# A change to a kernel

A Trainium2 kernel in Tile. Each change is traced through the code before it is run; then its result is given, and at the end why.

## The inputs

From the reference program:

~~~python
kernel_name = 'mk_gnn_preln_d1_gnn_r8_e6f850'
def setup_inputs(seed: int=0):
    np.random.seed(seed)
    _w = jnp.asarray
    def _rec_inputs():
        import jax
        import jax.numpy as jnp
        _gk = jax.random.key(seed)
        x = -0.000202 + 1 * jax.random.normal(jax.random.fold_in(_gk, 1), (12500, 128), jnp.float32)
        _s = jax.random.randint(jax.random.fold_in(_gk, 2), (200000,), 0, 12500, jnp.int32)
        _d = jax.random.randint(jax.random.fold_in(_gk, 3), (200000,), 0, 12500, jnp.int32)
        _loop = jnp.arange(12500, dtype=jnp.int32)
        src = jnp.concatenate([_s, _d, _loop])
        dst = jnp.concatenate([_d, _s, _loop])
        _o = jnp.argsort(dst, stable=True)
        src = src[_o]
        dst = dst[_o]
        edge_attr_20 = -8.62073e-06 + 0.999901 * jax.random.normal(jax.random.fold_in(_gk, 12), (412500, 20), jnp.float32)
        edge_weight = jax.random.uniform(jax.random.fold_in(_gk, 13), (412500,), jnp.float32, 0.0, 0.999999)
        return (x, src, dst, edge_attr_20, edge_weight)
    x, src, dst, edge_attr_20, edge_weight = _rec_inputs()
    def _L0_gnn_setup():
        import jax, jax.numpy as jnp
        import numpy as np
        N_ATOMS = 6250
        N_EDGES = 200000
        N_ATOM_BASIS = 128
        N_RBF = 20
        N_FILTERS = 128
        LOG2 = 0.6931471805599453
        def ssp(x):
            return jax.nn.softplus(x) - LOG2
        key = jax.random.key(seed)
        ks = jax.random.split(key, 16)
        x = jax.random.normal(ks[0], (N_ATOMS, N_ATOM_BASIS), dtype=jnp.float32)
        f_ij = jax.random.normal(ks[1], (N_EDGES, N_RBF), dtype=jnp.float32)
        rcut_ij = jax.random.uniform(ks[2], (N_EDGES,), dtype=jnp.float32)
        idx_i = jnp.sort(jax.random.randint(ks[3], (N_EDGES,), 0, N_ATOMS))
        idx_j = jax.random.randint(ks[4], (N_EDGES,), 0, N_ATOMS)
        s = lambda fi: 1.0 / np.sqrt(fi)
        W_in2f = jax.random.normal(ks[5], (N_ATOM_BASIS, N_FILTERS), dtype=jnp.float32) * s(N_ATOM_BASIS)
        W_f1 = jax.random.normal(ks[6], (N_RBF, N_FILTERS), dtype=jnp.float32) * s(N_RBF)
        b_f1 = jnp.zeros((N_FILTERS,), dtype=jnp.float32)
        W_f2 = jax.random.normal(ks[7], (N_FILTERS, N_FILTERS), dtype=jnp.float32) * s(N_FILTERS)
        b_f2 = jnp.zeros((N_FILTERS,), dtype=jnp.float32)
        W_o1 = jax.random.normal(ks[8], (N_FILTERS, N_ATOM_BASIS), dtype=jnp.float32) * s(N_FILTERS)
        b_o1 = jnp.zeros((N_ATOM_BASIS,), dtype=jnp.float32)
        W_o2 = jax.random.normal(ks[9], (N_ATOM_BASIS, N_ATOM_BASIS), dtype=jnp.float32) * s(N_ATOM_BASIS)
        b_o2 = jnp.zeros((N_ATOM_BASIS,), dtype=jnp.float32)
        return {'x': x, 'f_ij': f_ij, 'rcut_ij': rcut_ij, 'idx_i': idx_i, 'idx_j': idx_j, 'W_in2f': W_in2f, 'W_f1': W_f1, 'b_f1': b_f1, 'W_f2': W_f2, 'b_f2': b_f2, 'W_o1': W_o1, 'b_o1': b_o1, 'W_o2': W_o2, 'b_o2': b_o2}
    _L0_gnn_all = _L0_gnn_setup()
    _L0_gnn_in = {k: v for k, v in _L0_gnn_all.items() if k in ('W_in2f', 'W_f1', 'b_f1', 'W_f2', 'b_f2', 'W_o1', 'b_o1', 'W_o2', 'b_o2')}
    del _L0_gnn_all
    return {'x': x, 'src': src, 'dst': dst, 'edge_attr_20': edge_attr_20, 'edge_weight': edge_weight, 'L0_gnn_W_in2f': _L0_gnn_in['W_in2f'], 'L0_gnn_W_f1': _L0_gnn_in['W_f1'], 'L0_gnn_b_f1': _L0_gnn_in['b_f1'], 'L0_gnn_W_f2': _L0_gnn_in['W_f2'], 'L0_gnn_b_f2': _L0_gnn_in['b_f2'], 'L0_gnn_W_o1': _L0_gnn_in['W_o1'], 'L0_gnn_b_o1': _L0_gnn_in['b_o1'], 'L0_gnn_W_o2': _L0_gnn_in['W_o2'], 'L0_gnn_b_o2': _L0_gnn_in['b_o2']}
~~~

## The kernel

This version passes the check below. Parts that the changes do not touch are left out, as marked.

~~~python
from contextlib import ExitStack
import concourse.bass as bass
import concourse.tile as tile
from concourse import mybir
from concourse.ap import dram_disjoint_views
from concourse.masks import make_identity
from concourse._compat import with_exitstack
F32 = mybir.dt.float32
BF16 = mybir.dt.bfloat16
F16 = mybir.dt.float16
I32 = mybir.dt.int32
AF = mybir.ActivationFunctionType
ALU = mybir.AluOpType
PSUM = bass.MemoryType.PSUM
P = 128
TG = 16
CH = 512
NCHUNK = TG * P // CH
QT = CH // P
SEGS = (88, 40, 30, 14, 14, 8, 8)
XK = 300
RW = P + 1
VIEWS = 16
BG = 8
ZR = 8
ZN = 1
WR = 32
UT = 6
# ... lines 29 to 34 stand in the diff
@with_exitstack
def gnn_kernel(
    ctx: ExitStack,
    tc: tile.TileContext,
    x: bass.AP,
    src_t: bass.AP,
    dst_t: bass.AP,
    dst_c: bass.AP,
# ... lines 43 to 55 left out
):
    nc = tc.nc
    N, D = x.shape
    NG, _, RBF, _ = f_t.shape
    NT = NG * TG
    assert D == P and src_t.shape == (P, NT)
    NTILE = ceil_div(N, P)
    SUMT = ceil_div(N + P, P)
# ... lines 64 to 70 stand in the diff
    class Segment:
        def __init__(self, k):
            self.g0 = sum(SEGS[:k])
            self.c0 = self.g0 * NCHUNK
            self.c1 = min((self.g0 + SEGS[k]) * NCHUNK, NCH)
            own = [c * CH * N // n_edges for c in (self.c0, self.c1)]
# ... lines 77 to 93 left out
    def sbuf(name, shape, dtype=F32):
        return const.tile(shape, dtype, name=name)
    def spread(t, n):
        return t[:, None, :].to_broadcast([t.shape[0], n, P])
    QN = QT * P
    NQ = ceil_div(N, QN)
    NC = NG * NCHUNK
    NPART = ceil_div(NC, P)
    WP = 3 * WR
# ... lines 103 to 107 left out
    for c in range(NC):
        n = c * CH * N // n_edges
        table_of.append(0 if n < QN - NEAR - P else min(n // QN, NQ - 1) + 1)
    ident = sbuf("ident", [P, P])
    eps = sbuf("eps", [P, 1])
    half = sbuf("half", [P, 1])
    win, wf1, wf2, wo1, wo2 = (sbuf(n, [P, P]) for n in ("win", "wf1", "wf2", "wo1", "wo2"))
# ... lines 115 to 120 stand in the diff
    ones = sbuf("ones", [P, 1])
    flag = sbuf("flag", [1, 1], I32)
    after = sbuf("after", [P, P], F16)
    rest_of = sbuf("rest_of", [P, P], F16)
    turn = sbuf("turn", [P, NCHUNK, QT])
    places = sbuf("places", [P, P])
    bf12 = sbuf("bf12", [P, P])
    zero = sbuf("zero", [P, ZR * RW])
    bad = sbuf("bad", [1, NFLAG])
    none = sbuf("none", [P, 3 * P], BF16)
    h3 = tc.dram_tile([NTILE * P, 3 * P], BF16, name="h3")
    h3_t = [tc.dram_tile([r, 3 * P], BF16, name=f"h3_{i}") for i, (_, r) in enumerate(tables)]
    rel_d = tc.dram_tile([NC, CH], BF16, name="rel_d")
    sums = tc.dram_tile([SUMT * P, P], F32, name="sums")
    segs = [Segment(k) for k in range(len(SEGS))]
    ln = ctx.enter_context(tc.tile_pool(name="ln", bufs=2))
    state = ctx.enter_context(tc.tile_pool(name="state", bufs=1))
    early_room = state.tile([P, NTILE * P], F32, name="early_room", tag="agg")
    parts_c = [(c0, min(P, NC - c0)) for c0 in range(0, NC, P)]
    dc = [early_room[:, k * CH:(k + 1) * CH].bitcast(I32) for k in range(NPART)]
# ... lines 141 to 146 stand in the diff
        return early_room[0:1, rows_at + k * NC:rows_at + (k + 1) * NC]
    first = early_row(0).bitcast(I32)
    base, last_w, strays, kept_in = (early_row(k) for k in range(1, 5))
    def load_x(q):
# ... lines 151 to 163 stand in the diff
    def bounds(i, engine):
        h = heads[i]
        c0 = h.start
        while c0 < h.stop:
            t = table_of[c0]
            c1 = next((c for c in range(c0, h.stop) if table_of[c] != t), h.stop)
            engine.memset(base[:, c0:c1], float(tables[t][0]))
            engine.memset(last_w[:, c0:c1], float(tables[t][1] - WR))
            c0 = c1
            yield
    def shift(i):
        h = heads[i]
        nc.vector.tensor_sub(strays[:, h], first[:, h], base[:, h])
        nc.vector.tensor_scalar(kept_in[:, h], strays[:, h], 0.0, None, op0=ALU.max)
        nc.vector.tensor_tensor(kept_in[:, h], kept_in[:, h], last_w[:, h], op=ALU.min)
        nc.vector.tensor_copy(shifts[i], kept_in[:, h])
        nc.vector.tensor_tensor(strays[:, h], strays[:, h], kept_in[:, h], op=ALU.not_equal)
        nc.vector.tensor_reduce(bad[:, NFLAG - 1 - i:NFLAG - i], strays[:, h],
                                axis=mybir.AxisListType.X, op=ALU.max)
    def part_load(k):
        c0, n = parts_c[k]
        nc.sync.dma_start(dc[k][:n, :], dst_c[c0:c0 + n, :])
    def relative(k):
        n = parts_c[k][1]
        d0 = ln.tile([P, 1], F32, name="d0")
        nc.vector.tensor_copy(d0[:n, :], dc[k][:n, 0:1])
        nc.vector.tensor_scalar(rel[:n, k, :], dc[k][:n, :], d0[:n, :], None, op0=ALU.subtract)
    def rel_store(k):
        c0, n = parts_c[k]
        nc.sync.dma_start(rel_d[c0:c0 + n, :], rel[:n, k, :])
    def ranges(psum):
        ends = ln.tile([P, 2, NPART], F32, name="ends", bufs=1)
        for i, op in enumerate((ALU.max, ALU.min)):
            for k in range(NPART):
                nc.vector.tensor_reduce(ends[:, i, k:k + 1], rel[:, k, :],
                                        axis=mybir.AxisListType.X, op=op)
                yield
        nc.vector.tensor_scalar(ends[:, 0, :], ends[:, 0, :], float(WR), None, op0=ALU.is_ge)
        nc.vector.tensor_scalar(ends[:, 1, :], ends[:, 1, :], 0.0, None, op0=ALU.is_lt)
        while quads:
            yield
        worst = ln.tile([P, 1], F32, name="worst_rel", bufs=1)
        nc.vector.tensor_reduce(worst, ends, axis=mybir.AxisListType.XY, op=ALU.max)
        nbad = psum.tile([P, QT, P], F32, name="nbad", tag="acc")[:1, 0, :1]
# ... lines 208 to 228 stand in the diff
        nc.gpsimd.affine_select(out=after, in_=after, compare_op=ALU.is_ge, fill=0.0, base=-1,
                                pattern=[[1, P]], channel_multiplier=-1)
        nc.gpsimd.memset(zero, 0.0)
        nc.gpsimd.memset(before, 1.0)
        nc.gpsimd.affine_select(out=before, in_=before, compare_op=ALU.is_ge, fill=0.0, base=-1,
                                pattern=[[-1, P]], channel_multiplier=1)
        nc.gpsimd.iota(spare, pattern=[[1, 1]], base=N, channel_multiplier=1,
                       allow_small_or_imprecise_dtypes=True)
# ... lines 237 to 239 left out
        nc.vector.memset(rel[:, NPART - 1, :], 0.0)
# ... lines 241 to 243 left out
            nc.vector.memset(turn[:, :, t:t + 1], -1.0 if t % 2 else 1.0)
        nc.vector.tensor_scalar(prow_i, prow_i, 7, None, op0=ALU.logical_shift_right)
        nc.vector.tensor_copy(prow, prow_i)
        nc.vector.scalar_tensor_tensor(after, ident, BIG, after, op0=ALU.mult, op1=ALU.add)
# ... lines 248 to 254 stand in the diff
        nc.sync.dma_start(wo1, w_o1)
        nc.sync.dma_start(wo2, w_o2)
        nc.sync.dma_start(bo1, b_o1[:, None])
        nc.sync.dma_start(bo2, b_o2[None, :].to_broadcast([P, P]))
    def late_biases(psum):
        nc.vector.tensor_scalar(nbo1, bo1, -1.0, None, op0=ALU.mult)
        b12 = psum.tile([P, QT, P], F32, name="b12_out", tag="acc")[:, 0, :]
        nc.tensor.matmul(b12, bo1.to_broadcast([P, P]), wo2, start=True, stop=True)
# ... lines 263 to 329 stand in the diff
        nc.scalar.activation(r, z, AF.Relu, bias=bias)
    def softplus_end(a, r):
        softplus_logs(a)
        nc.vector.tensor_add(r, r, a)
    def softplus_logs(a):
        nc.scalar.activation(a, a, AF.Exp, scale=-1.0)
        nc.scalar.activation(a, a, AF.Ln, bias=half, scale=0.5)
    def x_pieces(t0, n):
        n0 = t0 * P
        full = min(n, N // P - t0)
# ... lines 340 to 347 left out
        for p, cs, rows in pieces:
            nc.sync.dma_start(xo[:p, cs, :], x[rows, :].rearrange("(c p) f -> p c f", p=p))
    def x_bias(xo, pieces):
        for p, cs, rows in pieces:
            xi = xo[:p, cs, :]
            nc.vector.tensor_add(xi, xi, spread(bo2[:p, :], xi.shape[1]))
    def finish(t0, n, sT, quad, psum, z, xo=None, bank=("v", 3)):
# ... lines 355 to 363 left out
        nc.scalar.activation(a_n, z, AF.Abs, bias=bo1)
# ... lines 365 to 372 left out
        for p, cs, rows in pieces:
# ... lines 374 to 376 left out
        for p, cs, rows in pieces:
# ... lines 378 to 381 left out
        rows = sums[:, :].rearrange("(p a c) f -> a p (c f)", p=P, a=parts)
# ... lines 383 to 394 left out
            rcut = edge.tile([P, TG], F32, name="rcut")
# ... lines 396 to 408 left out
            row = edge.tile([P, TG], I32, name="row")
# ... lines 410 to 426 left out
                near = quad.tile([P, 3, P], BF16, name="near")
# ... lines 428 to 438 left out
                acc = psum.tile([P, P], F32, name="acc")
# ... lines 440 to 457 left out
    with tc.tile_pool(name="edge", bufs=2) as edge, tc.tile_pool(
        name="quad", bufs=3
    ) as quad, tc.tile_pool(name="psum", bufs=1, space=PSUM) as psum, tc.tile_pool(name="state_ps", bufs=1, space=PSUM) as state_ps:
        NB = 2
        SB = 8
        kept = {}
# ... lines 464 to 466 left out
        def clear(seg):
# ... lines 468 to 479 left out
            full = (NBLK - 1) // BG * BG
# ... lines 481 to 483 left out
            for b in range(full, NBLK):
# ... lines 485 to 487 left out
                for r in range(2):
                    r0 = seg.row(b) + r * half + low
                    todo.append((seg.views[VIEWS][r0:r0 + n * ZR, :]
                                 .rearrange("(q c) f -> q (c f)", c=ZR), zero[:n, :]))
            return todo
        class Group:
            def __init__(self, g):
                self.g = g
# ... lines 496 to 528 stand in the diff
                self.near[c] = edge.tile([WP, P], BF16, name="near", bufs=8)
                start = nc.sync.value_load(shifts[i][0:1, at:at + 1], min_val=0,
                                           max_val=tables[t][1] - WR)
                nc.sync.dma_start(self.near[c], h3_t[t][bass.ds(start, WR), :]
                                  .rearrange("r (k f) -> (r k) f", f=P))
            def columns(self):
                if len(self.cols) == 3:
                    w, src_i, _ = self.cols
                    part = edge.tile([P, SB * TG], I32, name="part")
                    nc.vector.tensor_scalar(part[:, :w], src_i[:, :w], 7, None,
                                            op0=ALU.logical_shift_right)
                    blk = edge.tile([P, SB * TG], F32, name="blk")
                    nc.vector.tensor_copy(blk[:, :w], part[:, :w])
                    nc.vector.tensor_scalar(src_i[:, :w], src_i[:, :w], P - 1, None,
# ... lines 543 to 548 stand in the diff
                        r = row[:, i, :w]
                        nc.vector.tensor_scalar(r, blk[:, :w], float(i - seg.b0), 0.0,
                                                op0=ALU.add, op1=ALU.max)
                        nc.vector.tensor_scalar(r, r, float(seg.b1 - seg.b0), float(P),
                                                op0=ALU.min, op1=ALU.mult)
                        nc.vector.scalar_tensor_tensor(r, blk[:, :w], float(seg.T * P), r,
                                                       op0=ALU.mult, op1=ALU.add)
                    row_t = row[:, :, :w].rearrange("p i (c t) -> p i c t", t=QT)
                    start = edge.tile([P, SB * TG], F32, name="start")
                    start_t = start[:, :w].rearrange("p (c t) -> p c t", t=QT)
                    nc.vector.tensor_copy(start_t[:, :, 0], row_t[:, 0, :, 0])
                    nc.vector.tensor_add(start_t[:, :, 1:3], row_t[:, 0, :, 1:3],
                                         row_t[:, 1, :, 1:3])
                    for t, half in ((1, -1.0), (2, 0.0)):
                        nc.vector.tensor_scalar(start_t[:, :, t], start_t[:, :, t], 0.5,
                                                seg.T * P / 2 + half, op0=ALU.mult, op1=ALU.add)
                    nc.vector.tensor_scalar(start_t[:, :, 3], row_t[:, 1, :, 3],
                                            seg.T * P - 1.0, None, op0=ALU.add)
                    self.cols += [blk, place, start]
                self.rcut, self.blk, self.place, self.start = (t[:, self.at] for t in self.cols[2:])
            def hidden(self, c):
                z = psum.tile([P, 2, CH], F32, name="z")
                for k in range(2):
                    rows = slice(32 * (c + k), 32 * (c + k) + RBF)
# ... lines 573 to 590 stand in the diff
                    inb, count_ps[:, None, :NBLK].to_broadcast([P, QT, NBLK]),
                    self.blk[:, c * QT:(c + 1) * QT, None].to_broadcast([P, QT, NBLK]),
                    op=ALU.is_equal)
                self.inb[c] = inb.rearrange("p t b -> p (t b)")
            def rank(self, c):
                seg = self.seg
                if c == 0:
                    self.top = edge.tile([P, TG], F32, name="top")
# ... lines 599 to 606 left out
                nc.tensor.matmul(free, after, self.inb[c], start=k == seg.c0, stop=False,
                                 skip_group_check=True)
                kept["inb"] = self.inb[c]
            def rank_end(self, c):
                nc.vector.tensor_reduce(self.top[:, c * QT:(c + 1) * QT], free_v,
                                        axis=mybir.AxisListType.X, op=ALU.max)
                seg = self.seg
                if self.g * NCHUNK + c == seg.c1 - 1:
# ... lines 615 to 617 left out
                    self.limit(i, ALU.is_lt, seg.low, used[:, :, :NBLK - 1])
                    self.limit(i + 1, ALU.is_lt, seg.low_last, used[:, :, NBLK - 1:])
                    both = used.rearrange("p (r t) b -> p r t b", t=2)
                    nc.vector.tensor_add(both[:, :, 0, :], both[:, :, 0, :], both[:, :, 1, :])
                    for b0, b1 in ((0, seg.b0), (seg.b0, seg.b1), (seg.b1, NBLK)):
                        i += 1
                        if b0 < b1:
                            self.limit(i + 1, ALU.is_gt, seg.tiles(b0) * P // 2,
                                       both[:, :, 0, b0:b1])
                if c == self.n - 1 or self.g == 0:
                    w = slice(c * QT if self.g == 0 else 0, (c + 1) * QT)
                    top = self.top[:, w]
                    nc.vector.scalar_tensor_tensor(top, top, -BIG,
                                                   turn.rearrange("p c t -> p (c t)")[:, w],
                                                   op0=ALU.add, op1=ALU.mult)
                    nc.vector.tensor_add(top, top, self.start[:, w])
                    nc.vector.tensor_scalar(self.slot[:, w], top, 0.0, float(seg.rows - 1),
                                            op0=ALU.max, op1=ALU.min)
            def pass_on(self):
                nc.tensor.matmul(free, rest_of, kept["inb"], start=False, stop=False,
                                 skip_group_check=True)
# ... lines 639 to 642 left out
            def limit(self, k, op, bound, used):
                ext = state.tile([1, 1], F32, name="ext")
                nc.vector.tensor_reduce(ext, used, axis=mybir.AxisListType.XY,
# ... lines 646 to 654 stand in the diff
                if self.g * NCHUNK + c < 2:
                    nc.tensor.matmul(v.rearrange("p t f -> p (t f)"),
                                     ones[0:1, :].to_broadcast([1, P]), spread(bf12[0:1, :], QT),
                                     start=True, stop=False, skip_group_check=True)
                else:
                    nc.scalar.activation(v, spread(bf12, QT), AF.Copy)
                return v
            def value(self, c, v):
                r = self.pair[c // 2 * 2][:, c % 2, :]
                for i in range(QT):
                    nc.tensor.matmul(v[:, i, :], r[:, i * P:(i + 1) * P], wf2,
# ... lines 666 to 675 stand in the diff
                    j = c * QT + i
                    nc.scalar.activation(hg[:, i, :], ps[:, i, :], AF.Copy,
                                         scale=self.rcut[:, j:j + 1])
                return hg
            def message(self, c, v, hg):
                if c % 2 == 0:
                    kept["o"] = quad.tile([P, 2 * QT, RW], F32, name="o", bufs=4)
                    w = min(2, self.n - c) * QT
                    nc.vector.tensor_copy(kept["o"][:, :w, P], self.place[:, c * QT:c * QT + w])
                o = kept["o"][:, c % 2 * QT:(c % 2 + 1) * QT, :]
                nc.vector.tensor_mul(o[:, :, :P], v, hg)
                views = self.seg.views
                for i in range(QT):
                    j = c * QT + i
                    put = nc.gpsimd.indirect_dma_start(
                        out=views[j % VIEWS],
                        out_offset=bass.IndirectOffsetOnAxis(ap=self.slot[:, j:j + 1], axis=0),
                        in_=o[:, i, :],
                        in_offset=None,
                    )
                    if i == 0 and self.g * NCHUNK + c == self.seg.cleared:
                        for name in self.seg.clears:
                            tc.add_manual_dep(
                                put.ins, name,
                                mybir.DependencyInfo(mybir.DependencyClass.Sync,
                                                     mybir.DependencyReason.DATA),
                                reason="cleared slots")
# ... lines 703 to 732 left out
                to = edge.tile([P, UT, P], F32, name="to", bufs=3)
# ... lines 734 to 745 left out
                        self.acc[b // QT] = psum.tile([P, QT, P], F32, name="acc", tag=tag,
                                                      bufs=bufs)
# ... lines 748 to 768 left out
        groups = {}
        NEXT = table_of.index(1) - 1
        LG, LW, LR, LZ = 12, 6, 6, 4
        def of(k):
            return groups[k // NCHUNK], k % NCHUNK
        hgs, ats, vs, bs = {}, {}, {}, {}
        summed = []
        owed = []
        made = {}
        def part(name, upto, make):
            for j in range(made.get(name, -1) + 1, min(upto, NCH - 1) + 1):
                make(*of(j))
                made[name] = j
        def pairs(make):
            return lambda g, c: None if c % 2 else make(g, c)
        def rows(g, c):
# ... lines 785 to 791 stand in the diff
        def hidden_log(g, c):
            g.hidden_log(c)
        def hidden_end(g, c):
            g.hidden_end(c)
        def window(g, c):
            g.window(c)
            ats[g.g * NCHUNK + c] = g.at_w
        def group(j):
            if j not in groups and j < NG:
                groups[j] = Group(j)
        def ranks(j):
            if 0 <= j < NCH:
                g, c = of(j)
                g.rank(c)
                yield
                g.rank_end(c)
        tops, ps = [], {}
        def step(k, units=()):
# ... lines 810 to 821 stand in the diff
            tops.clear()
            for c in owed:
                c.keep()
            owed.clear()
            if has(k + 1):
# ... lines 827 to 844 stand in the diff
                for _ in r:
                    pass
            for r in ready[-1:]:
                next(r, None)
                tops.append(r)
            part("log", min(k + LZ - 1, made["hidden"]), pairs(hidden_log))
            part("hidden", k + LZ, pairs(hidden))
# ... lines 852 to 855 left out
        zeros = {}
        units = {}
# ... lines 858 to 869 left out
        at = [seg.c1 + 9 for seg in segs[:-1]]
        work = [sum(seg.tiles(b) for b in range(NBLK)) for seg in segs[:-1]]
        end = NCH + 6
# ... lines 873 to 887 left out
        units[k] = [todo[0][1:]]
# ... lines 889 to 917 left out
        def early_homes():
            for q in range(NX):
                if q < 6:
                    yield q, quad.tile([P, QT, P], F32, name="xo", bufs=6)
                elif q < 12:
                    yield q, ln.tile([P, QT, P], F32, name="xo", tag=("xb", "xT", "left")[q // 2 - 3],
                                     bufs=2)
# ... lines 925 to 927 left out
        def late_homes():
            t = None
            for q in range(NX, NQ):
                i = (q - NX) % 2
                if i == 0:
                    if q < NX + 8:
                        t = edge.tile([P, NCHUNK, CH], BF16, name="xr", tag="rel", bufs=4)
                        t = t.rearrange("p c e -> p (c e)").bitcast(F32)
                    else:
                        t = edge.tile([P, NB, CH], F32, name="xf", tag="f")
                        t = t.rearrange("p b e -> p (b e)")
# ... lines 939 to 944 stand in the diff
            shift(1)
            for k in range(1, NPART):
                relative(k)
                if k + 1 < NPART:
                    part_load(k + 1)
                yield
                yield
# ... lines 952 to 956 left out
        def side():
            others = rest()
            for i in range(1000):
                if i % 9 == 0 and 2 + i // 9 < NQ:
                    quads.append(make_h(2 + i // 9, psum))
                for m in list(quads):
                    if next(m, 1):
                        quads.remove(m)
                if i >= 5 and next(others, 1) and not quads and 2 + i // 9 >= NQ:
                    return
                yield
# ... lines 968 to 1000 stand in the diff
                    if u == 0:
# ... lines 1002 to 1010 stand in the diff
                    next(x_early, None)
                if k >= NCH - 2:
                    next(x_late, None)
            summed[0].add(summed[1])
# ... lines 1015 to 1059 left out
    with tc.If(missed > 0):
        with tc.tile_pool(name="any_e", bufs=2) as edge, tc.tile_pool(
            name="any_q", bufs=2
        ) as quad, tc.tile_pool(name="any_ps", bufs=1, space=PSUM) as psum:
# ... lines 1064 to 1080 left out
    f_t = np.pad(edge_attr, ((0, pad), (0, 0)))
    f_t = f_t.reshape(-1, NCHUNK, CH, n_rbf).transpose(0, 1, 3, 2)
# ... lines 1083 to 1102 left out
~~~

## The check

Each version is built for the chip and then run in the instruction-level simulator with its race detector on. The run must end, and the outputs must be finite and agree with the reference within bounds. A version can fail by a data race, a semaphore race, a deadlock, NaN or inf, wrong values, a read of memory that it has not written, or a refusal by the build. The simulator fills memory that was never written with NaN and refuses most reads of bytes that still belong to an earlier tile. Tile gives a tile its slot at its first write; tiles of one tag take their slots in the order in which the code first writes them, while other ready work may be reordered; a deadlock over slots is found when the kernel is built.

## Change 1, to the kernel above

~~~diff
--- before.py
+++ after.py
@@ -29,6 +29,7 @@
 BIG = float(1 << 11)
 EPS = 1e-5
 FIRST = 64
+DIRECT = 6
 NEAR = 2 * P
 def ceil_div(a, b):
     return -(-a // b)
@@ -64,7 +65,7 @@
     parts = next(n for n in range(3, SUMT + 1) if SUMT % n == 0)
     const = ctx.enter_context(tc.tile_pool(name="const", bufs=1))
     NBLK = NTILE
-    NFLAG = 6 * len(SEGS) + 9
+    NFLAG = 6 * len(SEGS) + 11
     QB = QT * NBLK
     assert sum(SEGS) == NG
     NCH = ceil_div(n_edges, CH)
@@ -115,6 +116,9 @@
     bf1, nbf1, bo1 = (sbuf(n, [P, 1]) for n in ("bf1", "nbf1", "bo1"))
     bf2, bo2 = (sbuf(n, [P, P]) for n in ("bf2", "bo2"))
     nbo1 = sbuf("nbo1", [P, 1])
+    node = sbuf("node", [P, 1])
+    hb_first = sbuf("hb_first", [P, 1, 3, P], BF16)
+    x_first = sbuf("x_first", [P, 1, P])
     before = sbuf("before", [P, P])
     spare = sbuf("spare", [P, 1])
     prow = sbuf("prow", [WP, 1])
@@ -141,6 +145,8 @@
     rel = early_room[:, NPART * CH:NPART * CH * 3 // 2 + CH].bitcast(BF16)
     rel = rel[:, :NPART * CH].rearrange("p (k e) -> p k e", e=CH)
     rows_at = NPART * CH * 3 // 2 + CH
+    assert DIRECT < NPART
+    dst_near = early_room[:, CH:(DIRECT + 1) * CH].bitcast(I32).rearrange("p (k e) -> p k e", e=CH)
     heads = [slice(0, FIRST), slice(FIRST, NC)]
     shifts = [sbuf(f"shift{i}", [1, h.stop - h.start], I32) for i, h in enumerate(heads)]
     def early_row(k):
@@ -151,13 +157,26 @@
         n = min(QT, NTILE - q * QT)
         full = min(n, N // P - q * QT)
         xb = ln.tile([P, QT, P], F32, name="xb")
+        i0 = int(q == 0)
         if full < n:
             nc.vector.memset(xb[:, full:n, :], 0.0)
             nc.sync.dma_start(xb[:N % P, full, :], x[q * QN + full * P:N, :])
         if full:
-            nc.sync.dma_start(xb[:, :full, :], x[q * QN:q * QN + full * P, :]
+            nc.sync.dma_start(xb[:, i0:full, :], x[q * QN + i0 * P:q * QN + full * P, :]
                               .rearrange("(c p) f -> p c f", p=P))
         return xb
+    def near_load(a, b):
+        nc.sync.dma_start(dst_near[:, a:b, :],
+                          dst_c[a:b, :][None, :, :].to_broadcast([P, b - a, CH]))
+    def near_check():
+        row = dst_near[0:1, :, :].rearrange("p k e -> p (k e)")
+        over = early_row(5)[:, 1:2]
+        for i, op in enumerate((ALU.max, ALU.min)):
+            nc.vector.tensor_reduce(over, row, axis=mybir.AxisListType.X, op=op)
+            nc.vector.tensor_scalar(bad[:, NFLAG - 4 - i:NFLAG - 3 - i], over,
+                                    float(P - 1) if i == 0 else 0.0, None,
+                                    op0=ALU.is_gt if i == 0 else ALU.is_lt)
+            yield
     def first_load(i):
         h = heads[i]
         nc.sync.dma_start(first[:, h], dst_c[h, 0:1].rearrange("c o -> o c"))
@@ -208,21 +227,36 @@
         nc.tensor.matmul(nbad, worst, ones, start=True, stop=True)
         nc.vector.tensor_copy(bad[:, NFLAG - 3:NFLAG - 2], nbad)
     def constants():
-        early[0] = load_x(0)
-        part_load(0)
-        first_load(0)
-        nc.sync.dma_start(win, w_in2f)
-        for j in range(NCHUNK):
-            nc.sync.dma_start(wf1[32 * j:32 * j + RBF, :], w_f1)
+        nc.sync.dma_start(x_first[:, 0, :], x[:P, :])
+        nc.scalar.dma_start(wf1[:RBF, :], w_f1)
         nc.scalar.preload_act_table_set("natural_log_exp_and_others")
+        nc.scalar.dma_start(win, w_in2f)
         nc.scalar.dma_start(bf1, b_f1[:, None])
         nc.scalar.dma_start(wf2, w_f2)
         nc.scalar.dma_start(bf2, b_f2[None, :].to_broadcast([P, P]))
+        group(0)
+        g = groups[0]
+        g.load_f(0)
+        g.load_f(1)
+        g.load_src()
+        nc.sync.dma_start(wf1[32:32 + RBF, :], w_f1)
+        near_load(0, 1)
+        g.load_rcut()
+        near_load(1, 3)
+        for j in (2, 3):
+            g.load_f(j)
+            nc.sync.dma_start(wf1[32 * j:32 * j + RBF, :], w_f1)
+        early[0] = load_x(0)
+        first_load(0)
+        part_load(0)
+        near_load(3, DIRECT)
         make_identity(nc, ident)
         for _ in bounds(0, nc.gpsimd):
             pass
         prow_i = early_room[:WP, rows_at + 5 * NC:rows_at + 5 * NC + 1].bitcast(I32)
         nc.gpsimd.iota(prow_i, pattern=[[0, 1]], base=0, channel_multiplier=43)
+        nc.gpsimd.iota(node, pattern=[[1, 1]], base=0, channel_multiplier=1,
+                       allow_small_or_imprecise_dtypes=True)
         nc.gpsimd.iota(places, pattern=[[1, P]], base=0, channel_multiplier=0,
                        allow_small_or_imprecise_dtypes=True)
         nc.gpsimd.memset(after, 1.0)
@@ -248,7 +282,7 @@
         nc.vector.tensor_scalar(rest_of, after, -1.0, 1.0, op0=ALU.mult, op1=ALU.add)
     def biases(psum):
         nc.vector.tensor_scalar(nbf1, bf1, -1.0, None, op0=ALU.mult)
-        b12 = psum.tile([P, QT, P], F32, name="b12", tag="acc")[:, 0, :]
+        b12 = psum.tile([P, QT, P], F32, name="b12", tag="v", bufs=3)[:, 0, :]
         nc.tensor.matmul(b12, bf1.to_broadcast([P, P]), wf2, start=True, stop=True)
         nc.vector.tensor_add(bf12, b12, bf2)
     def late_loads():
@@ -263,67 +297,71 @@
         nc.vector.tensor_add(bo2, b12, bo2)
     early = {}
     quads = []
-    def make_h(q, psum):
+    def make_h(q, psum, first=False):
         n = min(QT, NTILE - q * QT)
-        xb = early.pop(q, None)
+        i0 = int(q == 0)
+        if first:
+            i0, n = 0, 1
+        xb = x_first if first else early.pop(q, None)
         if xb is None:
             xb = load_x(q)
             for _ in range(3):
                 yield
         st = ln.tile([P, QT, 6], F32, name="st")
         mv = ln.tile([P, QT, 2], F32, name="mv")
-        for i in range(n):
+        for i in range(i0, n):
             nc.vector.bn_stats(st[:, i, :], xb[:, i, :])
             nc.vector.bn_aggr(mv[:, i, :], st[:, i, :])
         rs = ln.tile([P, QT], F32, name="rs")
-        nc.scalar.activation(rs[:, :n], mv[:, :n, 1], AF.Ln, bias=eps)
-        nc.scalar.activation(rs[:, :n], rs[:, :n], AF.Exp, scale=-0.5)
+        nc.scalar.activation(rs[:, i0:n], mv[:, i0:n, 1], AF.Ln, bias=eps)
+        nc.scalar.activation(rs[:, i0:n], rs[:, i0:n], AF.Exp, scale=-0.5)
         yield
         ve = ln.tile([P, QT], F32, name="ve")
-        nc.vector.tensor_scalar(ve[:, :n], mv[:, :n, 1], EPS, -0.5, op0=ALU.add, op1=ALU.mult)
+        nc.vector.tensor_scalar(ve[:, i0:n], mv[:, i0:n, 1], EPS, -0.5, op0=ALU.add, op1=ALU.mult)
         r2 = ln.tile([P, QT], F32, name="r2")
-        nc.vector.tensor_mul(r2[:, :n], rs[:, :n], rs[:, :n])
-        nc.vector.tensor_mul(r2[:, :n], r2[:, :n], ve[:, :n])
-        nc.vector.scalar_tensor_tensor(rs[:, :n], r2[:, :n], 1.5, rs[:, :n],
+        nc.vector.tensor_mul(r2[:, i0:n], rs[:, i0:n], rs[:, i0:n])
+        nc.vector.tensor_mul(r2[:, i0:n], r2[:, i0:n], ve[:, i0:n])
+        nc.vector.scalar_tensor_tensor(rs[:, i0:n], r2[:, i0:n], 1.5, rs[:, i0:n],
                                        op0=ALU.add, op1=ALU.mult)
-        for i in range(n):
+        for i in range(i0, n):
             nc.vector.tensor_scalar(xb[:, i, :], xb[:, i, :], mv[:, i, 0:1], rs[:, i:i + 1],
                                     op0=ALU.subtract, op1=ALU.mult)
         yield
         xps = psum.tile([P, QT, P], F32, name="xps", tag="acc")
-        for i in range(n):
+        for i in range(i0, n):
             nc.tensor.transpose(xps[:, i, :], xb[:, i, :], ident)
         xT = ln.tile([P, QT, P], F32, name="xT")
-        nc.scalar.activation(xT[:, :n, :], xps[:, :n, :], AF.Relu)
+        nc.scalar.activation(xT[:, i0:n, :], xps[:, i0:n, :], AF.Relu)
         yield
         hps = psum.tile([P, QT, P], F32, name="hps", tag="acc")
-        for i in range(n):
+        for i in range(i0, n):
             nc.tensor.matmul(hps[:, i, :], xT[:, i, :], win, start=True, stop=True)
-        hb = ln.tile([P, QT, 3, P], BF16, name="hb")
-        nc.scalar.activation(hb[:, :n, 0, :], hps[:, :n, :], AF.Copy)
+        hb = hb_first if first else ln.tile([P, QT, 3, P], BF16, name="hb")
+        nc.scalar.activation(hb[:, i0:n, 0, :], hps[:, i0:n, :], AF.Copy)
         yield
         left = ln.tile([P, QT, P], F32, name="left")
-        nc.vector.tensor_sub(left[:, :n, :], hps[:, :n, :], hb[:, :n, 0, :])
-        nc.scalar.activation(hb[:, :n, 1, :], left[:, :n, :], AF.Copy)
+        nc.vector.tensor_sub(left[:, i0:n, :], hps[:, i0:n, :], hb[:, i0:n, 0, :])
+        nc.scalar.activation(hb[:, i0:n, 1, :], left[:, i0:n, :], AF.Copy)
         yield
-        nc.vector.tensor_sub(hb[:, :n, 2, :], left[:, :n, :], hb[:, :n, 1, :])
+        nc.vector.tensor_sub(hb[:, i0:n, 2, :], left[:, i0:n, :], hb[:, i0:n, 1, :])
         for (b, rows), table in zip(tables, h3_t):
-            lo = max(0, b - q * QN) // P
+            lo = max(i0, max(0, b - q * QN) // P)
             hi = min(n, (b + rows - q * QN) // P)
             if lo < hi:
                 r = q * QN + lo * P - b
                 nc.sync.dma_start(
                     table[r:r + (hi - lo) * P, :].rearrange("(c p) f -> p c f", p=P),
                     hb[:, lo:hi, :, :].rearrange("p c k f -> p c (k f)"))
-                if b + rows == QN:
+                if b + rows == QN and not first:
+                    kept["first"] = True
                     yield
             if q == NQ - 1:
                 for r in range(NTILE * P - b, rows, P):
                     if r >= 0:
                         nc.sync.dma_start(table[r:r + P, :], none)
         nc.sync.dma_start(
-            h3[q * QN:q * QN + n * P, :].rearrange("(c p) f -> p c f", p=P),
-            hb[:, :n, :, :].rearrange("p c k f -> p c (k f)"))
+            h3[q * QN + i0 * P:q * QN + n * P, :].rearrange("(c p) f -> p c f", p=P),
+            hb[:, i0:n, :, :].rearrange("p c k f -> p c (k f)"))
         yield
     def softplus_parts(a, r, z, bias):
         nc.scalar.activation(a, z, AF.Abs, bias=bias)
@@ -496,33 +534,41 @@
                 self.seg = next(s for s in segs if s.g0 * NCHUNK <= g * NCHUNK < s.c1)
                 self.n = min(NCHUNK, NCH - g * NCHUNK)
                 if g % NB == 0:
-                    f = edge.tile([P, NB, CH], F32, name="f")
-                    for j in range(NCHUNK):
-                        nc.sync.dma_start(f[32 * j:32 * j + RBF, :, :],
-                                          f_t[g:g + NB, j].rearrange("b k n -> k b n"))
-                    kept["f"] = f
+                    kept["f"] = edge.tile([P, NB, CH], F32, name="f")
+                    for j in range(NCHUNK if g else 0):
+                        self.load_f(j)
                 self.f = kept["f"][:, g % NB, :]
                 i = g - self.seg.g0
                 if i % SB == 0:
                     w = min(SB, ceil_div(self.seg.c1, NCHUNK) - g) * TG
                     cols = slice(g * TG, g * TG + w)
                     src_i = edge.tile([P, SB * TG], I32, name="src_i")
-                    nc.sync.dma_start(src_i[:, :w], src_t[:, cols])
                     rcut = edge.tile([P, SB * TG], F32, name="rcut")
-                    nc.sync.dma_start(rcut[:, :w], rcut_t[:, cols])
+                    self.load_src = lambda: nc.sync.dma_start(src_i[:, :w], src_t[:, cols])
+                    self.load_rcut = lambda: nc.sync.dma_start(rcut[:, :w], rcut_t[:, cols])
+                    if g:
+                        self.load_src()
+                        self.load_rcut()
                     kept["cols"] = [w, src_i, rcut]
                 self.cols = kept["cols"]
                 self.at = slice(i % SB * TG, (i % SB + 1) * TG)
-                if g == 0:
-                    rel_store(0)
-                self.rel = edge.tile([WP, NCHUNK, CH], BF16, name="rel", bufs=4)
-                nc.sync.dma_start(self.rel, rel_d[g * NCHUNK:(g + 1) * NCHUNK, :][None, :, :]
-                                  .to_broadcast([WP, NCHUNK, CH]))
+                self.rel = None
+                if (g + 1) * NCHUNK > DIRECT:
+                    self.rel = edge.tile([WP, NCHUNK, CH], BF16, name="rel", bufs=4)
+                    nc.sync.dma_start(self.rel, rel_d[g * NCHUNK:(g + 1) * NCHUNK, :][None, :, :]
+                                      .to_broadcast([WP, NCHUNK, CH]))
                 self.inb = {}
                 self.pair = {}
                 self.near = {}
+            def load_f(self, j):
+                g = self.g
+                nc.sync.dma_start(kept["f"][32 * j:32 * j + RBF, :, :],
+                                  f_t[g:g + NB, j].rearrange("b k n -> k b n"))
             def rows(self, c):
                 k = self.g * NCHUNK + c
+                if k < DIRECT:
+                    return
+                assert "first" in kept
                 t = table_of[k]
                 i = int(k >= FIRST)
                 at = k - heads[i].start
@@ -543,6 +589,8 @@
                                             op0=ALU.bitwise_and)
                     place = edge.tile([P, SB * TG], F32, name="place")
                     nc.vector.tensor_copy(place[:, :w], src_i[:, :w])
+                    self.rcut, self.blk, self.place = (t[:, self.at] for t in (self.cols[2], blk, place))
+                    yield
                     seg = self.seg
                     row = edge.tile([P, 2, SB * TG], F32, name="row_of")
                     for i in range(2):
@@ -573,18 +621,36 @@
                     nc.tensor.matmul(z[:, k, :], wf1[rows, :], self.f[rows, :],
                                      start=True, stop=True)
                 self.pair[c] = z
+            def hidden_half(self, k):
+                if k == 0:
+                    self.z = psum.tile([P, 2, CH], F32, name="z")
+                rows = slice(32 * k, 32 * k + RBF)
+                nc.tensor.matmul(self.z[:, k, :], wf1[rows, :], self.f[rows, :],
+                                 start=True, stop=True)
             def hidden_log(self, c):
                 z = self.pair[c]
                 a = quad.tile([P, 2, CH], F32, name="a", bufs=2)
+                self.pair[c] = z, a
+                self.logs(z, a)
+            def logs(self, z, a):
                 nc.scalar.activation(a, z, AF.Abs, bias=bf1)
                 nc.scalar.activation(a, a, AF.Exp, scale=-1.0)
-                self.pair[c] = z, a
                 nc.scalar.activation(a, a, AF.Ln, bias=half, scale=0.5)
             def hidden_end(self, c):
                 z, a = self.pair[c]
                 r = quad.tile([P, 2, CH], F32, name="r")
                 nc.vector.scalar_tensor_tensor(r, z, nbf1, a, op0=ALU.max, op1=ALU.add)
                 self.pair[c] = r
+            def halves(self, z):
+                a = quad.tile([P, 2, CH], F32, name="a", bufs=2)
+                r = quad.tile([P, 2, CH], F32, name="r")
+                self.pair[0] = r
+                for k in range(2):
+                    self.logs(z[:, k, :], a[:, k, :])
+                    yield
+                    nc.vector.scalar_tensor_tensor(r[:, k, :], z[:, k, :], nbf1, a[:, k, :],
+                                                   op0=ALU.max, op1=ALU.add)
+                    yield
             def blocks(self, c):
                 inb = quad.tile([P, QT, NBLK], F16, name="inb")
                 nc.vector.tensor_tensor(
@@ -646,9 +712,14 @@
                                         op=ALU.max if op == ALU.is_gt else ALU.min)
                 nc.vector.tensor_scalar(bad[:, k:k + 1], ext, float(bound), None, op0=op)
             def window(self, c):
-                at = quad.tile([WP, CH], BF16, name="at")
-                nc.vector.tensor_scalar(at, self.rel[:, c, :], prow[:WP, :], None,
-                                        op0=ALU.is_equal)
+                k = self.g * NCHUNK + c
+                at = quad.tile([P, CH], BF16, name="at")
+                if k < DIRECT:
+                    nc.vector.tensor_scalar(at, dst_near[:, k, :], node, None, op0=ALU.is_equal)
+                else:
+                    at = at[:WP, :]
+                    nc.vector.tensor_scalar(at, self.rel[:, c, :], prow[:WP, :], None,
+                                            op0=ALU.is_equal)
                 self.at_w = at
             def bias(self, c):
                 v = psum.tile([P, QT, P], F32, name="v", bufs=3)
@@ -666,10 +737,16 @@
                                      start=False, stop=True, skip_group_check=True)
                 return v
             def pick(self, c, at, ps):
-                near = self.near.pop(c)
+                if self.g * NCHUNK + c < DIRECT:
+                    parts = [hb_first[:, 0, j, :] for j in range(3)]
+                else:
+                    parts = [self.near.pop(c)]
                 for i in range(QT):
-                    nc.tensor.matmul(ps[:, i, :], at[:, i * P:(i + 1) * P], near,
-                                     start=i == 0, stop=i == QT - 1, skip_group_check=True)
+                    for j, rows in enumerate(parts):
+                        nc.tensor.matmul(ps[:, i, :], at[:, i * P:(i + 1) * P], rows,
+                                         start=i == 0 and j == 0,
+                                         stop=i == QT - 1 and j == len(parts) - 1,
+                                         skip_group_check=True)
             def picked(self, c, ps):
                 hg = quad.tile([P, QT, P], F32, name="hg", bufs=2)
                 for i in range(QT):
@@ -785,7 +862,8 @@
             g.rows(c)
         def blocks(g, c):
             if c == 0:
-                g.columns()
+                for _ in g.columns():
+                    pass
             g.blocks(c)
         def hidden(g, c):
             g.hidden(c)
@@ -810,12 +888,14 @@
             def has(j):
                 return 0 <= j < NCH
             group((k + LG) // NCHUNK)
-            part("rows", min(k + LW, 2 * k + 3, NEXT if k < NEXT - 3 else NCH), rows)
+            part("rows", min(k + LW, NEXT if k < NEXT - 3 else NCH) if k > 1 else DIRECT - 1, rows)
             for c, u in units:
                 c.load(u + AHEAD)
             if has(k):
                 g, c = of(k)
                 g.message(c, vs.pop(k), hgs.pop(k))
+            if k == 1:
+                part("end", 2, pairs(hidden_end))
             for r in tops:
                 for _ in r:
                     pass
@@ -827,18 +907,19 @@
                 g, c = of(k + 1)
                 hgs[k + 1] = g.picked(c, ps.pop(k + 1))
                 vs[k + 1] = g.value(c, bs.pop(k + 1))
+                if k == 1:
+                    part("hidden", 4, pairs(hidden))
             if has(k + 2):
                 g, c = of(k + 2)
                 ps[k + 2] = psum.tile([P, QT, P], F32, name="picked", tag="v", bufs=3)
                 g.pick(c, ats.pop(k + 2), ps[k + 2])
-                if k + 2 > 0:
-                    bs[k + 2] = g.bias(c)
+                bs[k + 2] = g.bias(c)
             part("window", k + 3, window)
             part("end", min(k + LZ - 2, made.get("log", -1)), pairs(hidden_end))
-            part("blocks", min(k + LR + 1, 2 * k + 3), blocks)
+            part("blocks", min(k + LR + 1, k + 1 + k // 2), blocks)
             for c, u in units:
                 c.compare(u)
-            upto = max(made["rank"], min(k + LR, 2 * k + 3))
+            upto = max(made["rank"], min(k + LR, k + 1 + k // 2))
             ready = [ranks(j) for j in range(made["rank"] + 1, upto + 1)]
             made["rank"] = upto
             for r in ready[:-1]:
@@ -939,6 +1020,7 @@
                 yield q, as_quad(t[:, i * CH:(i + 1) * CH])
         def rest():
             first_load(1)
+            yield from near_check()
             part_load(1)
             late_loads()
             yield from bounds(1, nc.vector)
@@ -968,33 +1050,69 @@
         with tc.manual_schedule():
             constants()
             nc.scalar.activation(count_ps, places, AF.Copy)
-            h = [make_h(q, psum) for q in range(2)]
-            next(h[0])
-            next(h[0])
-            relative(0)
-            shift(0)
-            group(0)
-            early[1] = load_x(1)
-            next(h[0])
-            part("hidden", 0, hidden)
-            part("blocks", 0, blocks)
-            next(h[0])
+            lone, h0, h1 = make_h(0, psum, True), make_h(0, psum), make_h(1, psum)
+            g = groups[0]
+            next(lone)
+            biases(psum)
+            next(lone)
+            next(lone)
+            part("window", 0, window)
+            columns = g.columns()
+            next(columns)
+            next(lone)
+            g.hidden_half(0)
+            halves = g.halves(g.z)
+            bs[0] = g.bias(0)
+            next(lone)
+            g.blocks(0)
+            next(halves)
             ready = ranks(0)
             next(ready)
-            next(h[0])
-            part("log", 0, hidden_log)
+            next(lone)
+            ps[0] = psum.tile([P, QT, P], F32, name="picked", tag="v", bufs=3)
+            g.pick(0, ats.pop(0), ps[0])
+            hgs[0] = g.picked(0, ps.pop(0))
+            next(halves)
+            for _ in columns:
+                pass
             next(ready, None)
-            made["rank"] = 0
-            next(h[0])
-            part("rows", 1, rows)
-            biases(psum)
-            part("end", 0, hidden_end)
-            bs[0] = groups[0].bias(0)
+            vs[0] = g.value(0, bs.pop(0))
+            g.hidden_half(1)
+            part("window", 1, window)
+            ps[1] = psum.tile([P, QT, P], F32, name="picked", tag="v", bufs=3)
+            g.pick(1, ats.pop(1), ps[1])
+            bs[1] = g.bias(1)
+            g.message(0, vs.pop(0), hgs.pop(0))
+            next(halves)
+            hgs[1] = g.picked(1, ps.pop(1))
+            g.blocks(1)
+            next(halves)
+            for _ in ranks(1):
+                pass
+            vs[1] = g.value(1, bs.pop(1))
+            made.update(rank=1, blocks=1, hidden=1, end=1, log=1, rows=DIRECT - 1)
+            part("window", 2, window)
+            ps[2] = psum.tile([P, QT, P], F32, name="picked", tag="v", bufs=3)
+            g.pick(2, ats.pop(2), ps[2])
+            bs[2] = g.bias(2)
+            part("hidden", 3, pairs(hidden))
+            part("log", 3, pairs(hidden_log))
+            next(h0)
+            relative(0)
+            rel_store(0)
+            early[1] = load_x(1)
             group(1)
+            group(2)
+            shift(0)
+            next(h0)
+            next(h0)
+            next(h1)
+            part("window", 3, window)
             aside = side()
             x_early, x_late = x_ahead(early_homes()), x_ahead(late_homes())
-            for k in range(-3, max(NCH, max(units) + 1)):
-                for seg, d in zeros.get(k, ()):
+            assert all(k > 0 for k in units)
+            for k in range(1, max(NCH, max(units) + 1)):
+                for seg, d in (zeros.get(k, []) if k > 1 else zeros.get(0, []) + zeros.get(1, [])):
                     seg.clears.append(nc.sync.dma_start(*d).ins.name)
                 now = units.get(k, ())
                 for c, u in now:
@@ -1002,9 +1120,10 @@
                         for i in range(AHEAD):
                             c.load(i)
                 step(k, now)
-                if k >= -1:
-                    for m in h:
-                        next(m, None)
+                for _ in range(3 if k == 1 else 1):
+                    next(h0, None)
+                for _ in range(2 if k == 2 else 1):
+                    next(h1, None)
                 if k > NEXT - 3:
                     next(aside, None)
                 if k >= XK:
~~~

### Trace

1. Hunks in order.
 - `DIRECT = 6` is added, and `NFLAG` grows by 2.
 - New const tiles: `node`, `hb_first` and `x_first`.
 - `dst_near` is a view of `early_room` columns 512 to 3584, which are `dc[1]` to `dc[6]`.
 - `load_x` skips block 0 of quad 0. `near_load` and `near_check` are new.
 - `constants` reorders the loads and creates group 0. `b12` moves to PSUM tag `v`.
 - `make_h` gains `first` and `i0`.
 - `Group` defers group 0's loads, and has no `rel` when all its chunks are below 6.
 - `columns` becomes a generator. `hidden_half`, `logs` and `halves` are new.
 - `window` and `pick` get a direct branch for chunks 0 to 5.
 - `step` gets new bounds for `rows`, `blocks` and `rank`, and extra calls at k == 1.
 - The prologue is written out by hand, and the loop starts at k = 1 instead of -3.

2. Sizes. NG = sum(SEGS) = 202, NC = 808, NCH = ceil(412500/512) = 806, NPART = 7 and NTILE = 98. `assert DIRECT < NPART` holds with 6 < 7. `rows_at` = 5888, and `early_row(5)` ends at 10736, inside 98*128 = 12544 columns. `prow_i` takes its column 0 and `over` its column 1, so they do not overlap.

3. Is `dst_near` overwritten while it is still needed? Window k reads `dc[k+1]`. `part_load(1)` runs inside `rest()`, after `yield from near_check()`. `table_of` is 0 while int(15.5*c) < 128, so for c up to 8; index(1) = 9 and NEXT = 8. `if k > NEXT - 3: next(aside, None)` first runs at k = 6, and `side` reaches `others` at i = 5, so k = 11. The step's `part("window", k + 3, window)` has passed chunk 5 at k = 2. The order is safe.

4. Are the direct operands right? `near_load` fills all 128 partitions by broadcast. `tensor_scalar(at, dst_near[:, k, :], node, ...)` compares int32 data with a fp32 [P, 1] scalar; the Trainium skill says the engine converts such streams, exactly below 2^24. The first 3072 sorted edges reach about node 93, under 128, and `near_check` flags anything else in `bad[NFLAG-4]` and `bad[NFLAG-5]`, clear of NFLAG-3, -2 and -1.

5. Does the three-part `pick` accumulate correctly? Only `i == 0 and j == 0` has `start`, which by the Trainium skill's rule on `first_mm` clears the bank's bits. Each later i finds its columns clear at j = 0 and overwrites them, then adds at j = 1 and 2. The sum of the three bf16 parts results.

6. Is `hb_first` complete before `pick(0)`? `lone` yields after `rs`, normalisation, `xT`, part 0 and part 1, and its sixth `next` writes part 2 and stores the rows. Six `next(lone)` calls stand before `g.pick(0, ...)`. The sixth closes it. `h0` has i0 = 1, matching `load_x(0)`, which fills blocks 1 to 3; block 0 of `xb` is never read.

7. Does `assert "first" in kept` hold? In step 1 `rows` stops at 5. In step 2 it goes to min(14, 8) = 8 and reaches chunk 6. `h0` has had three calls before the loop and three after step 1; its sixth call reaches the table-0 store, if that table ends at QN (the tables are left out). The flag is set in time. `h1` has had 1 + 1 + 2 + 1 + 1 = 6 calls by the end of k = 4, so its stores precede the table-1 reads of step 5.

8. Slots of tag `v`, three in number: `b12` is freed by the `bf12` add; `bs[0]`, `ps[0]` and `ps[1]` follow. At `bs[1]`, `ps[0]` has been read by `picked(0)`, so only `bs[0]` and `ps[1]` are live. At `bs[2]`, `bs[1]` and `ps[2]` are live. Three suffice.

9. Does `halves` run far enough? Its four `next` calls give logs 0, end 0, logs 1, end 1. `value(0)` follows the second and `value(1)` the fourth. `hidden(2)` takes `z` after the fourth. In step 1, `part("end", 2, ...)` precedes both `value(2)` and `hidden(4)`. Each read of `pair` has its writer before it.

10. Now the slots of the scatter. `message` uses `ap=self.slot[:, j:j + 1]`. Who writes columns 8 to 11 for chunk 2? In `rank_end`, for g == 0, `w = slice(c * QT if self.g == 0 else 0, (c + 1) * QT)`, so each chunk of group 0 writes only its own four columns. The prologue runs `ranks(0)` and `ranks(1)` to the end, and `made.update(rank=1, ...)` records that.

11. Step 1 by hand: `upto = max(1, min(1 + 6, 1 + 1 + 0))` = 2. So `ready` = [ranks(2)], `ready[:-1]` is empty, and `for r in ready[-1:]: next(r, None)` runs only `g.rank(c)` up to the `yield`. The generator goes into `tops`; `rank_end(2)` has not been issued.

12. Step 2 by hand: `has(2)` is true, so `g.message(c, vs.pop(k), hgs.pop(k))` is issued with c = 2. It issues four indirect DMAs whose offsets are `slot[:, 8]` to `slot[:, 11]`. Only afterwards comes `for r in tops: for _ in r: pass`, which issues `rank_end(2)` and with it the write of `slot[:, 8:12]`. The read stands before the write in the code.

13. Could something close this? Dependencies follow program order, so Tile makes the later write wait for the DMA, not the reverse. Before the change the bound was 2k + 3: step 0 reached rank 3, finishing rank 2 at once, so `message(2)` came well after its slots. With k + 1 + k // 2 the lead is one chunk at k = 1, and the newest rank is always half done. At k = 2 the bound is 4: rank 3 finishes in that step, in time for `message(3)`. Only chunk 2 is hit.

14. Are there earlier bytes in those columns? `slot`'s allocation is in left-out lines; what is printed shows group 0's columns written only by `rank_end`. Group 0 is the first user of its edge tiles, so the columns would hold unwritten memory.

15. Weighing. The read in `message(2)` of `slot[:, 8:12]` happens on every schedule, early in the run, and no printed line supplies those bytes. The build need not object, since the tile has its slot from chunks 0 and 1. The unwritten offsets should be reported at the indirect DMA itself, as an unwritten read or as an offset out of bounds, before any output is compared. The forecast is a failure on memory never written, with a small reserve for an initialisation of `slot` in the omitted lines.

Verdict before the run: it reads memory that it has not written, or goes out of bounds (chance of passing: 6 in 100).

### Result

The version read memory that it had not written, or went out of bounds.

~~~text
RuntimeError: Attempt to read data for sbuf tensor slot_260 (id: 58) accessed memory that's uninitialized
~~~

## Trying a fix

Step 12 found it: `slot_260`, likely group 0's tile (260 and 58 only identify it), has columns 8 to 11 read by `message(2)` before `rank_end(2)`. Groups 1 and 2 repeat the slip: their slots wait for ranks 7 and 11, finished only after messages 4 and 8.

~~~diff
--- before.py
+++ after.py
@@ -691,6 +691,6 @@
                             self.limit(i + 1, ALU.is_gt, seg.tiles(b0) * P // 2,
                                        both[:, :, 0, b0:b1])
-                if c == self.n - 1 or self.g == 0:
-                    w = slice(c * QT if self.g == 0 else 0, (c + 1) * QT)
+                if c == self.n - 1 or self.g < 3:
+                    w = slice(c * QT if self.g < 3 else 0, (c + 1) * QT)
                     top = self.top[:, w]
                     nc.vector.scalar_tensor_tensor(top, top, -BIG,
@@ -923,5 +923,5 @@
             ready = [ranks(j) for j in range(made["rank"] + 1, upto + 1)]
             made["rank"] = upto
-            for r in ready[:-1]:
+            for r in ready[:-1] if k > 1 else ready:
                 for _ in r:
                     pass
~~~

Step 1 now finishes rank 2 before `message(2)`. Groups 0 to 2 write four slot columns per chunk, and the bounds finish each of those ranks before its message. Group 3 needs rank 15, which finishes in step 10, before `message(12)`. No tile is added, and the `inb` order stays. The risk is a second fault in the rewritten prologue, in the left-out clearing or in the tables, that the early stop hid. Chance of passing: 77 in 100.

The patched version passed the check.

The run passed, so the unwritten `slot` read is gone; the patched version was not run on a chip. It cures the fault: the writes now come before their readers. No run tested either hunk alone. It gives up deferring `rank_end(2)` past `message(2)`, and groups 1 and 2 clamp slots per chunk instead of once. Draining `tops` before `g.message` could replace the step 1 hunk, but alone, without the other hunk, would leave `message(4)` early.

## Why change 1 failed

The deciding rule comes from the code: a write issued later cannot feed an earlier read. Before the change the bound `2 * k + 3`, from k = -3, finished rank 2 in step 0 and rank 7 in step 3. Capped by `k + LR`, it started rank 11 in step 5 and finished it in step 6, two steps before `message(8)`.

On a chip (not run) stale offsets would scatter messages into wrong rows, so the harm is real.

The trace in hindsight. The forecast before the change was right. Steps 11 and 12 decided it.

Step 13 is false in "Only chunk 2 is hit". In step 4 the bound is 7 and rank 7 is only started, so the messages of chunks 4 and 5 also read group 1's `slot` before its write. In step 7 the bound is 11 and rank 11 is only started, so `message(8)` in step 8 also precedes the write of group 2's `slot`. The patched version keeps that bound and writes these groups' slots chunk by chunk instead.

Step 7 is false in "min(14, 8)": `LW` is 6, so it is min(8, 8); the result, 8, stands.

Step 14 rested on the left-out allocation of `slot`; the message settles that the bytes were unwritten, though not which group's. Step 7's table end also lay in left-out lines.

To carry over. When a lookahead bound is reduced in a hand-pipelined loop, run the first steps and check that each consumer's index is finished, not merely started, before it is issued, including values written only at a group's last chunk.
